# Reworked input loads and DRAM-bounce transpose: unsplit loads for tile 0, per-half events in `to_features`, and the PE transpose for tile 2's `l3`

A Trainium2 kernel in raw Bass, reviewed for correctness before it was run.

## The reference

~~~python
import numpy as np
import jax
import jax.numpy as jnp
def _softmax(x, axis=-1):
    return jax.nn.softmax(x, axis=axis)
def _gelu(x):
    return jax.nn.gelu(x, approximate=True)
def _silu(x):
    return jax.nn.silu(x)
def _sigmoid(x):
    return jax.nn.sigmoid(x)
def _layernorm(x, axis=-1, eps=1e-05):
    m = jnp.mean(x, axis=axis, keepdims=True)
    v = jnp.var(x, axis=axis, keepdims=True)
    return (x - m) / jnp.sqrt(v + eps)
def _scatter_add(tgt, idx, src, axis=0):
    return tgt.at[idx].add(src)
def _segment_sum(src, seg, n):
    return jax.ops.segment_sum(src, seg, n)
kernel_name = 'mk_sandwich_d1_jaxref_r8_631e5f'
def setup_inputs(seed: int=0):
    np.random.seed(seed)
    _w = jnp.asarray
    def _L0_attn_setup():
        import jax, jax.numpy as jnp
        import numpy as np
        B, N, E, HD = (4, 256, 256, 128)
        E2 = 2 * E
        EPS = 1e-06
        key = jax.random.key(seed)
        ks = jax.random.split(key, 7)
        s = 0.02
        return {'x': jax.random.normal(ks[0], (B, N, E), dtype=jnp.float32), 'Wq1': jax.random.normal(ks[1], (E, HD), dtype=jnp.float32) * s, 'Wq2': jax.random.normal(ks[2], (HD, E2), dtype=jnp.float32) * s, 'Wk1': jax.random.normal(ks[3], (E, HD), dtype=jnp.float32) * s, 'Wk2': jax.random.normal(ks[4], (HD, E2), dtype=jnp.float32) * s, 'Wv': jax.random.normal(ks[5], (E, E2), dtype=jnp.float32) * s, 'Wo': jax.random.normal(ks[6], (E2, E), dtype=jnp.float32) * s, 'norm_w': jnp.ones((E2,), dtype=jnp.float32)}
    _L0_attn_in = _L0_attn_setup()
    def _L0_ffn_setup():
        import jax, jax.numpy as jnp
        import numpy as np
        N_BLOCKS = 6
        DIM = 256
        HIDDEN = 4 * DIM
        LN_EPS = 1e-05
        W_SCALE = 0.02
        def _block(x, w1, b1, w2, b2):
            h = jax.nn.gelu(jnp.einsum('bsd,hd->bsh', x, w1) + b1, approximate=False)
            return jnp.einsum('bsh,dh->bsd', h, w2) + b2 + x
        def _layernorm(x, g, b):
            mu = jnp.mean(x, axis=-1, keepdims=True)
            var = jnp.mean(jnp.square(x - mu), axis=-1, keepdims=True)
            return (x - mu) * jax.lax.rsqrt(var + LN_EPS) * g + b
        key = jax.random.key(seed)
        ks = jax.random.split(key, 4)
        x = jax.random.normal(ks[0], (4, 256, DIM), dtype=jnp.float32)
        W1 = jax.random.normal(ks[1], (N_BLOCKS, HIDDEN, DIM), dtype=jnp.float32) * W_SCALE
        B1 = jnp.zeros((N_BLOCKS, HIDDEN), dtype=jnp.float32)
        W2 = jax.random.normal(ks[2], (N_BLOCKS, DIM, HIDDEN), dtype=jnp.float32) * W_SCALE
        B2 = jnp.zeros((N_BLOCKS, DIM), dtype=jnp.float32)
        LN_G = jnp.ones((N_BLOCKS - 1, DIM), dtype=jnp.float32)
        LN_B = jnp.zeros((N_BLOCKS - 1, DIM), dtype=jnp.float32)
        return {'x': x, 'W1': W1, 'B1': B1, 'W2': W2, 'B2': B2, 'LN_G': LN_G, 'LN_B': LN_B}
    _L0_ffn_in = _L0_ffn_setup()
    _d = {'L0_attn_x': _L0_attn_in['x'], 'L0_attn_Wq1': _L0_attn_in['Wq1'], 'L0_attn_Wq2': _L0_attn_in['Wq2'], 'L0_attn_Wk1': _L0_attn_in['Wk1'], 'L0_attn_Wk2': _L0_attn_in['Wk2'], 'L0_attn_Wv': _L0_attn_in['Wv'], 'L0_attn_Wo': _L0_attn_in['Wo'], 'L0_attn_norm_w': _L0_attn_in['norm_w'], 'L0_ffn_W1': _L0_ffn_in['W1'], 'L0_ffn_B1': _L0_ffn_in['B1'], 'L0_ffn_W2': _L0_ffn_in['W2'], 'L0_ffn_B2': _L0_ffn_in['B2'], 'L0_ffn_LN_G': _L0_ffn_in['LN_G'], 'L0_ffn_LN_B': _L0_ffn_in['LN_B']}
    _x0 = _d['L0_attn_x']
    _d['L0_attn_x'] = jax.random.normal(jax.random.fold_in(jax.random.key(seed), 1), (4, 512, 256), dtype=_x0.dtype)
    del _x0
    return _d
def reference(L0_attn_x, L0_attn_Wq1, L0_attn_Wq2, L0_attn_Wk1, L0_attn_Wk2, L0_attn_Wv, L0_attn_Wo, L0_attn_norm_w, L0_ffn_W1, L0_ffn_B1, L0_ffn_W2, L0_ffn_B2, L0_ffn_LN_G, L0_ffn_LN_B):
    def _L0_attn_ref(x, Wq1, Wq2, Wk1, Wk2, Wv, Wo, norm_w):
        import jax, jax.numpy as jnp
        import numpy as np
        B, N, E, HD = (4, 256, 256, 128)
        E2 = 2 * E
        EPS = 1e-06
        q = jax.nn.silu(x @ Wq1 @ Wq2)
        log_f_raw = x @ Wk1 @ Wk2
        v = x @ Wv
        f = jax.nn.sigmoid(log_f_raw)
        log_f = jax.nn.log_sigmoid(f)
        a = jnp.exp(log_f)
        k = 1.0 - a
        def combine(c1, c2):
            a1, b1 = c1
            a2, b2 = c2
            return (a1 * a2, a2 * b1 + b2)
        _, h = jax.lax.associative_scan(combine, (a, k * v), axis=1)
        out = q * h
        out = out * jax.lax.rsqrt(jnp.mean(out * out, axis=-1, keepdims=True) + EPS)
        out = out * norm_w
        return out @ Wo
    def _L0_ffn_ref(x, W1, B1, W2, B2, LN_G, LN_B):
        import jax, jax.numpy as jnp
        import numpy as np
        N_BLOCKS = 6
        DIM = 256
        HIDDEN = 4 * DIM
        LN_EPS = 1e-05
        W_SCALE = 0.02
        def _block(x, w1, b1, w2, b2):
            h = jax.nn.gelu(jnp.einsum('bsd,hd->bsh', x, w1) + b1, approximate=False)
            return jnp.einsum('bsh,dh->bsd', h, w2) + b2 + x
        def _layernorm(x, g, b):
            mu = jnp.mean(x, axis=-1, keepdims=True)
            var = jnp.mean(jnp.square(x - mu), axis=-1, keepdims=True)
            return (x - mu) * jax.lax.rsqrt(var + LN_EPS) * g + b
        for i in range(N_BLOCKS):
            x = _block(x, W1[i], B1[i], W2[i], B2[i])
            if i < N_BLOCKS - 1:
                x = _layernorm(x, LN_G[i], LN_B[i])
        return x
    x = L0_attn_x
    x = x + _layernorm(_L0_attn_ref(_layernorm(x, axis=-1), L0_attn_Wq1, L0_attn_Wq2, L0_attn_Wk1, L0_attn_Wk2, L0_attn_Wv, L0_attn_Wo, L0_attn_norm_w), axis=-1)
    x = x + _layernorm(_L0_ffn_ref(_layernorm(x, axis=-1), L0_ffn_W1, L0_ffn_B1, L0_ffn_W2, L0_ffn_B2, L0_ffn_LN_G, L0_ffn_LN_B), axis=-1)
    return x
_drawn_inputs = setup_inputs
def setup_inputs(seed=0):
    import zlib
    import numpy as np
    out = dict(_drawn_inputs(seed))
    spreads = {'L0_attn_norm_w': (1.0, 0.2),
     'L0_ffn_B1': (0.0, 0.1),
     'L0_ffn_B2': (0.0, 0.1),
     'L0_ffn_LN_G': (1.0, 0.2),
     'L0_ffn_LN_B': (0.0, 0.1)}
    factors = {'L0_attn_Wk1': 6.352, 'L0_attn_Wk2': 6.374}
    for name, (base, spread) in spreads.items():
        noise = np.random.default_rng([zlib.crc32(name.encode()), seed]).standard_normal(out[name].shape)
        drawn = base * np.exp(spread * noise) if base else spread * noise
        out[name] = jnp.asarray(drawn.astype(out[name].dtype))
    for name, factor in factors.items():
        out[name] = (out[name] * factor).astype(out[name].dtype)
    return out
~~~

## The kernel before

This version passed the check below.

Parts that the change does not touch are left out, as marked.

~~~python
import numpy as np
import concourse.bass as bass
from concourse import mybir
from contextlib import ExitStack
NT = 4
NB = 6
SPIN = 13
TAIL = 3
TOK = 512
LAG = 3
RING = 4
EARLY = 2
XR = 4
HR = 4
SR = 2
EPS_LN = 1e-5
EPS_RMS = 1e-6
A_AT = [0.0, 20.4, 55.5, 91.9]
A_LONG = [22.0, 31.5, 43.7, 43.1]
F_AT = 50.01
W_AT = 10.46
F_MIX = 5.97
F_STEP = 2.62
LASTS = {"sync": 0.45, "scalar": 0.62, "vector": 0.68, "gpsimd": 1.3, "tensor": 1.52,
         "_st": 0.41, "_mv": 0.16, "_nm": 0.6, "_rs": 1.05, "_ve": 0.22, "_ng": 0.22, "_nb": 0.22, "ms": 0.16,
         "turn": 0.6, "turned": 0.6, "zk": 0.84, "zq": 0.84, "rms": 0.6, "proj": 1.6, "ua": 1.07, "u": 0.62,
         "t1": 0.6, "t2": 0.72, "a": 0.73, "scan": 1.28, "olo": 0.69, "wp_lo": 1.32, "o": 0.68, "ssum": 1.36,
         "f_rs": 0.75, "f_nm": 0.41, "x1": 0.8, "ghi": 0.7, "gf": 0.66,
         "wp_hi": 1.06, "wv_hi": 1.06, "wo_hi": 1.06, "wq1_hi": 0.42, "wk1_hi": 0.42,
         "wq2_lo": 1.45, "wk2_lo": 1.45, "wv_lo": 2.4, "wo_lo": 2.4, "wq1_lo": 0.42, "wk1_lo": 0.8,
         "wo_scaled": 1.9, "wo_sum": 1.15, "wo_mean": 0.16, "bias": 0.23, "nw": 0.22,
         "sum1": 1.45, "sum2": 1.45, "mu": 0.27, "va": 0.27, "vae": 0.16, "rsd": 2.92, "nn": 0.74, "y": 0.74,
         "ft": 0.38, "pre": 0.4, "end": 0.52, "part": 0.52, "z_vs": 0.2, "z_ng": 0.2, "z_ct": 0.47, "z_rs": 0.55, "eps": 0.1, "fin0": 0.41, "fin1": 0.75,
         "mhalf": 0.1, "quarter": 0.1, "half": 0.1, "one": 0.06, "warm": 2.9, "gelu_in": 1.6, "idle_in": 0.53, "spin": 5.3, "up_a": 0.39, "up_z": 0.39, "up_b": 0.39, "up_c": 0.39, "up_d": 0.39, "up_e": 0.39}
FREE = {"sync": 0.0, "scalar": 0.11, "vector": 0.09, "gpsimd": 0.05, "tensor": 0.16}
HOP = 0.07
LAND = 2.1
RATE = 2.4e5
def arrange(queues, ring_free, slot_free, moved):
# ... lines 40 to 47 left out
    def kept(who):
        if who[0] != "mm1":
            return shut
        last = who[1] == 4 * NB - 1
# ... lines 52 to 56 left out
    def free(places, freed_by, but=()):
        found = None
        for i, who in enumerate(places):
            if i in but:
                continue
# ... lines 62 to 70 left out
    def start(e, o):
        t = clock[e]
        for w in o[2]:
# ... lines 74 to 76 left out
            elif w[0] == "ring":
# ... lines 78 to 80 left out
                t = max(t, f[0])
                if w[1][0] == "turn" and w[1][1:3] not in slot_of:
                    f = free(slots, slot_free)
                    if f is None:
                        return None
            elif w[0] == "slot":
                if w[1:] not in slot_of:
                    return None
            elif w[0] == "give":
                f = free(slots, slot_free)
                if f is None:
# ... lines 92 to 151 left out
def sandwich(nc, x, wq1, wk1, wq2, wk2, wv, wo, nw, w1, b1, w2, b2, lng, lnb, ident_in, out):
    f32 = mybir.dt.float32
    f32r = mybir.dt.float32r
    ALU = mybir.AluOpType
    ACT = mybir.ActivationFunctionType
    ctx = ExitStack()
    with ctx:
        def sb(name, shape, dt=f32):
            return ctx.enter_context(nc.sbuf_tensor(name, shape, dt))
        X = sb("X", [128, NT, 4, 256])
        R = sb("R", [128, NT, 4, 256])
        XH = sb("XH", [128, XR, 2, TOK], f32r)
        XL = sb("XL", [128, XR, 2, TOK], f32r)
        WH = sb("WH", [128, 2, 4096], f32r)
        WL = sb("WL", [128, 2, 4096], f32r)
        STG = sb("STG", [128, SR, 1024])
        HH = sb("HH", [128, HR, TOK], f32r)
        HL = sb("HL", [128, HR, TOK], f32r)
        BS = sb("BS", [128, NB * 2])
        LG = sb("LG", [128, NB * 2 - 2])
        LB = sb("LB", [128, NB * 2 - 2])
        SA = sb("SA", [128, TOK])
        TB = sb("TB", [128, TOK])
        MB = sb("MB", [128, 2, TOK])
# ... lines 176 to 179 left out
        MU = sb("MU", [128, 16])
        VS = sb("VS", [128, 16])
        VN = sb("VN", [128, 16])
        RN = sb("RN", [128, 16])
        FB = sb("FB", [128, TOK])
        AB = sb("AB", [128, 2, TOK])
        KB = sb("KB", [128, 2, TOK])
        QB = sb("QB", [128, 4, TOK])
        SB = sb("SB", [128, 4, TOK])
        UH = sb("UH", [128, 2, TOK], f32r)
        UL = sb("UL", [128, 2, TOK], f32r)
        OH = sb("OH", [128, 2, TOK], f32r)
        OL = sb("OL", [128, 2, TOK], f32r)
        B1 = sb("B1", [128, NB * 8])
        NW = sb("NW", [128, 4])
        ID = sb("ID", [128, 128])
        ONE = sb("ONE", [128, 1])
        WARM = sb("WARM", [128, 1])
        QU = sb("QU", [128, 1])
        MH = sb("MH", [128, 16])
        ST = sb("ST", [128, NT, 4, 6])
        MV = sb("MV", [128, NT, 4, 2])
        VE = sb("VE", [128, NT, 4])
        RS = sb("RS", [128, NT, 4])
        MS = sb("MS", [128, NT, 4])
        NM = sb("NM", [128, NT, 4])
        NBS = sb("NBS", [128, NT, 4])
        HALF = sb("HALF", [128, 1])
        EPS = sb("EPS", [128, 1])
        BK = [ctx.enter_context(nc.psum_tensor(f"BK{i}", [128, TOK], f32)) for i in range(8)]
        PA = [BK[6], BK[7]]
        ACC = [[BK[4], BK[5]], [BK[6], BK[7]]]
        TURNS = nc.dram_tensor("turns", (3, TOK, 256), f32, kind="Internal").ap()
        FEATS = nc.dram_tensor("feats", (2, 2, 32, 2048), f32, kind="Internal").ap()
        SUMS = nc.dram_tensor("sums", (4 * NB, 2, 128, 16), f32, kind="Internal").ap()
        queues = {e: [] for e in ("sync", "scalar", "vector", "gpsimd", "tensor")}
        sems, place = {}, {}
        ring_free, slot_free = {}, {}
        bank_of, slot_of, moved = {}, {}, {}
        def op(engine, key, waits, emit, done=None, step=1):
            queues[engine].append((key, len(queues[engine]), waits, emit, done, step))
        def product(key, waits, emit, done, freed):
            ring_free[done] = freed
            op("tensor", key, [*waits, ("ring", done)], lambda e: emit(e, bank_of[done]), done)
        def load(key, dst, src, name, waits=(), engine="sync"):
            moved[name] = 4 * int(np.prod(dst.shape))
            op(engine, key, waits, lambda e: e.dma_start(dst, src), name, 16)
        AW = {"q1": 0, "k1": 256, "q2": 512, "k2": 1024, "v": 1536, "o": 2560}
        raw = {"q1": R[:, 3, 0, :], "k1": R[:, 3, 1, :],
               "q2": R[:, 3, 2:4, :].rearrange("p a n -> p (a n)"),
               "k2": R[:, 2, 0:2, :].rearrange("p a n -> p (a n)"),
               "v": R[:, 1, :, :].rearrange("p a n -> p (a n)"),
               "o": STG[:, 0, :]}
        size = {"q1": 256, "k1": 256, "q2": 512, "k2": 512, "v": 1024, "o": 1024}
        srcs = {"q1": wq1, "k1": wk1, "q2": wq2, "k2": wk2, "v": wv, "o": wo}
        for c in range(4):
            for h, queue in enumerate(("sync", "scalar")):
                rows = slice(64 * h, 64 * h + 64)
                load(-100 + 0.5 * c, X[rows, 0, c, :], x[0][rows, c, :], (f"ldx0{c}{queue}",), engine=queue)
        for w, key in (("q1", -97), ("k1", -96), ("q2", -93), ("k2", -92), ("v", -91)):
            load(key, raw[w], srcs[w], ("ldw_" + w,))
        load(-97.5, ID[:, :], ident_in, ("ldid",), engine="scalar")
        for t in range(1, NT):
            load(-80 + t, X[:, t, :, :], x[t], (f"ldx{t}",))
        load(-85, NW[:, :], nw, ("ldnw",))
        load(-84, raw["o"], srcs["o"], ("ldw_o",))
        load(-70, B1[:, :], b1, ("ldb1",))
        load(-69, BS[:, :], b2, ("ldb2",))
        load(-68, LG[:, :], lng, ("ldlg",))
        load(-67, LB[:, :], lnb, ("ldlb",))
        op("vector", -100, [], lambda e: e.memset(ONE[:, :], 1.0), ("one",))
        op("gpsimd", -100, [], lambda e: e.memset(MH[:, :], -0.5), ("mhalf",))
        op("gpsimd", -99, [], lambda e: e.memset(QU[:, :], 0.25), ("quarter",))
        op("gpsimd", 60, [], lambda e: e.memset(EPS[:, :], EPS_LN), ("eps",))
# ... lines 254 to 269 left out
        for w, key in (("q1", -60), ("k1", -11.5), ("q2", -12.6), ("k2", -12.4), ("v", -12.2)):
            a, early = AW[w], w in ("q1", "k1")
            split(-59 if w == "k1" else key, raw[w], WH[:, 1, a:a + size[w]], WL[:, 1, a:a + size[w]], "w" + w, [("ldw_" + w,)],
                  hi_waits=[("after", ("xhi", "l1", 0, 1))] if w in ("k2", "v") else [],
                  lo_waits=[("f_nm", c) for c in range(4)] + ([("after", ("xlo", "l1", 0, 1))] if w == "k1" else []), lo_engine="vector" if early else "gpsimd")
        op("gpsimd", -2, [("ldw_o",), ("nw",)],
# ... lines 276 to 284 left out
        for p in range(1, 1 + 4 * NB):
# ... lines 286 to 288 left out
            else:
                key = f_key(32 * (b - 1)) + 12.0 + 14.0 * i
                if b == 1:
                    key = A_AT[3] + A_LONG[3] + 8.0 + 12.0 * i
            slot = p % SR
            freed = []
            if p >= SR:
                prev = p - SR
                freed = [("wo_lo",)] if prev == 0 else [("wp_lo", prev, 0), ("wp_lo", prev, 1)]
            load(key - 12 if b else -60 + i, STG[:, slot, :], src, (f"ldp{slot}", p), freed)
            if b == 0:
                free = []
# ... lines 301 to 313 left out
        op("gpsimd", 5.0, [("ldb2",), ("ldlb",)],
           lambda e: e.tensor_tensor(BS[:, 2:], BS[:, 2:], LB[:, :], ALU.add), ("bias",))
        def feat(t, k):
            return R[:, t, :, k * 128:(k + 1) * 128]
        def by_chunk(ap):
            return ap.rearrange("p (c m) -> p c m", c=4)
        def stats(key, name, t, src, ready, gap=0.0):
# ... lines 321 to 347 left out
        def first_norm(K, src, ready):
# ... lines 349 to 364 left out
            for h in range(2):
                ev = ("turn", "l1", 0, h)
                def both(ap):
                    return ap.rearrange("p (k m) -> p k m", k=2)
                def tr(e, bank, h=h):
# ... lines 370 to 373 left out
                    return m
                product(K + 4 + 2 * h, [("f_nm", 2 * h), ("f_nm", 2 * h + 1), ("ldid",)], tr, ev, ("xlo", "l1", 0, h))
                part = slice(256 * h, 256 * h + 256)
                op("scalar", K + 4.5 + 2 * h, [ev, ("slot", "l1", 0)],
                   lambda e, ev=ev, part=part: e.activation(XH[:, slot_of["l1", 0], :, part], both(bank_of[ev][:, :]),
                                                            ACT.Copy), ("xhi", "l1", 0, h))
                op("vector", K + 5 + 2 * h, [("xhi", "l1", 0, h), ("slot", "l1", 0)],
                   lambda e, ev=ev, part=part: e.tensor_tensor(XL[:, slot_of["l1", 0], :, part], both(bank_of[ev][:, :]),
                                                               XH[:, slot_of["l1", 0], :, part].bitcast(f32),
                                                               ALU.subtract), ("xlo", "l1", 0, h))
        def first_up(K, q):
            w = ("q1", "k1")[q]
            half, ev = ("up_a", 0, q), ("up_z", 0, q)
            def some(what, h, first=False, last=False):
                part = slice(256 * h, 256 * h + 256)
                def emit(e, bank=None):
                    bank = bank_of[half] if bank is None else bank
# ... lines 391 to 396 left out
                return emit
            product(K, [("xhi", "l1", 0, 0), (f"w{w}_hi",), *([("after", ("up_z", 0, 0))] if q else [])], some("hh", 0, True), half, ("ulo", 0, q))
            op("tensor", K + 0.3, [("xhi", "l1", 0, 1), ("after", half)], some("hh", 1), ("up_b", q))
            op("tensor", K + 0.4, [("xlo", "l1", 0, 0), ("after", half)], some("hl", 0), ("up_c", q))
            op("tensor", K + 0.5, [(f"w{w}_lo",), ("after", half)], some("lh", 0), ("up_d", q))
            op("tensor", K + 0.6, [(f"w{w}_lo",), ("after", ("up_b", q))], some("lh", 1), ("up_e", q))
            op("tensor", K + 0.7, [("xlo", "l1", 0, 1), *(("after", (f"up_{x}", q)) for x in "bcde")],
               some("hl", 1, last=True), ev)
        def turn(key, name, t, ready, last_use, gap=1.2):
            slot_free[name, t] = last_use
            for k in range(2):
                def tr(e, bank, k=k):
                    for c in range(4):
                        m = e.transpose(bank[:, c * 128:(c + 1) * 128], R[:, t, c, k * 128:(k + 1) * 128], ID[:, :])
                    return m
                ev = ("turn", name, t, k)
                product(key + gap * k, [*ready, ("ldid",)], tr, ev, ("xlo", name, t, k))
                op("scalar", key + gap * k + 0.8, [ev, ("slot", name, t)],
                   lambda e, k=k, ev=ev: e.activation(XH[:, slot_of[name, t], k, :], bank_of[ev][:, :], ACT.Copy),
                   ("xhi", name, t, k))
                if name == "l3":
                    op("scalar", key + gap * k + 1.3, [ev, ("after", ("xhi", name, t, k))],
                       lambda e, k=k, ev=ev: e.activation(feat(t, k), by_chunk(bank_of[ev][:, :]), ACT.Copy),
                       ("xn", t, k))
                op("vector", key + gap * k + 1.5,
                   [("xhi", name, t, k), ("slot", name, t)] + ([("xn", t, k)] if name == "l3" else []),
                   lambda e, k=k, ev=ev: e.tensor_tensor(XL[:, slot_of[name, t], k, :], bank_of[ev][:, :],
                                                         XH[:, slot_of[name, t], k, :].bitcast(f32), ALU.subtract),
                   ("xlo", name, t, k))
        def to_features(key, name, t, place, tmp, ready, last_use, free):
            slot_free[name, t] = last_use
            swapped, moved_out, back = f"sw{place}", f"out{place}", f"back{place}"
            rows = FEATS[place].rearrange("k j (b c m) -> k j (b c) m", b=4, c=4)
            for k in range(2):
                op("vector", key + 0.7 * k, [*ready, *free],
                   lambda e, k=k: e.transpose(tmp[k].rearrange("p (b c i) -> p b c i", b=4, c=4),
                                              feat(t, k).rearrange("p c (b j) -> p b c j", b=4)), (swapped, k))
                for g in range(4):
                    load(key + 1 + 0.7 * k + 0.1 * g, rows[k, :, :, 32 * g:32 * g + 32],
                         tmp[k][32 * g:32 * g + 32].rearrange("j (b i) -> j b i", i=32), (moved_out, k, g), [(swapped, k)])
            for k in range(2):
                for b in range(4):
                    load(key + 6 + 0.7 * k + 0.1 * b, feat(t, k)[32 * b:32 * b + 32],
                         FEATS[place, k][:, 512 * b:512 * b + 512].rearrange("j (c m) -> j c m", c=4), (back, k, b),
                         [(moved_out, 1, 3)])
            for k in range(2):
                op("scalar", key + 11 + 0.8 * k, [(back, 1, 3), ("slot" if k else "give", name, t)],
                   lambda e, k=k: e.activation(by_chunk(XH[:, slot_of[name, t], k, :]), feat(t, k), ACT.Copy),
                   ("xhi", name, t, k))
                op("vector", key + 12 + 0.8 * k, [("xhi", name, t, k)],
                   lambda e, k=k: e.tensor_tensor(by_chunk(XL[:, slot_of[name, t], k, :]), feat(t, k),
                                                  by_chunk(XH[:, slot_of[name, t], k, :].bitcast(f32)), ALU.subtract),
                   ("xlo", name, t, k))
        def xt(name, t, k):
            return XH[:, slot_of[name, t], k, :], XL[:, slot_of[name, t], k, :]
        def mm3(e, dst, pairs, first=True, last=True, fresh=None):
            todo = []
            for (sh, sl), (mh, ml) in pairs:
                todo += [(sl, mh), (sh, ml), (sh, mh)]
            for i, (s, m) in enumerate(todo):
                r = e.matmul(dst, s, m, start=first and i == 0, stop=last and i == len(todo) - 1)
            return r
        def w_att(name, a, n):
            a += AW[name]
            return WH[:, 1, a:a + n], WL[:, 1, a:a + n]
        for t in range(NT):
            A, LONG = A_AT[t], A_LONG[t]
            def x_of(c, t=t):
                return X[:, t, c, :]
            def p_of(c):
                return PA[c // 2][:, (c % 2) * 256:(c % 2) * 256 + 256]
            x_in = (lambda c: [(f"ldx0{c}sync",), (f"ldx0{c}scalar",)]) if t == 0 else (lambda c, t=t: [(f"ldx{t}",)])
            raw_done = {0: [], 1: [("wv_lo",)], 2: [("wk2_lo",)], 3: [("wq1_lo",), ("wk1_lo",), ("wq2_lo",)]}[t]
            if t == 0:
                first_norm(A - 16, x_of, x_in)
            else:
                stats(A - 16, "l1", t, x_of, x_in, 0.5)
                norm(A - (20 if t == NT - 1 else 11), "l1", t, R[:, t], x_of, 0.5, raw_done)
                if t == NT - 1:
                    to_features(A - 16, "l1", t, 0, [SA[:, :], TB[:, :]], [("l1_nm", t, c) for c in range(4)], ("v", t, 3), [])
                else:
                    turn(A - 7.5, "l1", t, [("l1_nm", t, c) for c in range(4)], ("v", t, 3))
            for q in range(2):
                w = ("q1", "k1")[q]
# ... lines 481 to 495 left out
                else:
                    product(A - 3 + q, [("xhi", "l1", t, k) for k in range(2)] + [(f"w{w}_lo",)], up_hi, half, ("ulo", t, q))
                    op("tensor", A - 2.9 + q, [("xlo", "l1", t, k) for k in range(2)] + [("after", half)], up_lo, ev)
                ufree = [] if t < 1 else [("zq" if q == 0 else "zk", t - 1, 3)]
# ... lines 500 to 515 left out
            for m in range(4):
                M = A + 2.0 + (LONG - 2) / 4 * m
                i = 4 * t + m
                p = i % 2
                def before(name, d=2, i=i):
                    return [(name, (i - d) // 4, (i - d) % 4)] if i >= d else []
                zk, v = ("zk", t, m), ("v", t, m)
                product(M, [("ulo", t, 1), ("wk2_lo",)],
                        lambda e, bank, m=m: mm3(e, bank[:, :], [(w_att("k2", 128 * m, 128), (UH[:, 1, :], UL[:, 1, :]))]),
                        zk, ("t1", t, m))
                product(M + 1.0, [("xlo", "l1", t, 1), ("wv_lo",), ("after", zk)],
                        lambda e, bank, m=m, t=t: mm3(e, bank[:, :], [(w_att("v", 512 * k + 128 * m, 128), xt("l1", t, k))
                                                                      for k in range(2)]),
                        v, ("osq", t, m))
                ab, kb, qb, hb = AB[:, p, :], KB[:, p, :], QB[:, m, :], SB[:, m, :]
                last = "a" if i <= 8 else "t2"
                if t < 2:
                    op("scalar", M + 1.0, [zk, *before(last, 1)],
                       lambda e, zk=zk: e.activation(FB[:, :], bank_of[zk][:, :], ACT.Sigmoid), ("t1", t, m))
                    op("scalar", M + 1.7, [("t1", t, m), *before("scan")],
                       lambda e, ab=ab: e.activation(ab, FB[:, :], ACT.Sigmoid), ("a", t, m))
                else:
                    op("scalar", M + 1.0, [zk, *before(last, 1)],
                       lambda e, zk=zk: e.activation(FB[:, :], bank_of[zk][:, :], ACT.Tanh, scale=0.5), ("t1", t, m))
                    op("scalar", M + 1.7, [("t1", t, m), ("quarter",), *before("kv"), *before("a")],
                       lambda e, kb=kb: e.activation(kb, FB[:, :], ACT.Tanh, scale=0.25, bias=QU[:, :]), ("t2", t, m))
                    op("scalar", M + 2.4, [("t2", t, m), ("half",), *before("scan")],
                       lambda e, ab=ab, kb=kb: e.activation(ab, kb, ACT.Identity, scale=0.5, bias=HALF[:, :]), ("a", t, m))
                op("vector", M + 3.3, [v, ("a" if t < 2 else "t2", t, m)],
                   lambda e, kb=ab if t < 2 else kb, v=v: e.scalar_tensor_tensor(bank_of[v][:, :], kb, -1.0, bank_of[v][:, :],
                                                                ALU.add, ALU.mult), ("kv", t, m))
                op("vector", M + 4.8, [("kv", t, m), ("a", t, m)],
                   lambda e, ab=ab, v=v: e.tensor_tensor_scan(bank_of[v][:, :], ab, bank_of[v][:, :], 0.0,
                                                              ALU.mult, ALU.add), ("scan", t, m))
                op("vector", M + 6.0, [("scan", t, m), ("q", t, m)],
                   lambda e, qb=qb, v=v: e.tensor_tensor(bank_of[v][:, :], qb, bank_of[v][:, :], ALU.mult), ("o", t, m))
                op("scalar", M + 7.4, [("o", t, m), *before("proj")],
                   lambda e, v=v, p=p: e.activation(OH[:, p, :], bank_of[v][:, :], ACT.Copy), ("ohi", t, m))
                op("scalar", M + 9.0, [("olo", t, m)] + ([("rms", t - 1)] if t else []),
                   lambda e, v=v, hb=hb: e.activation(hb, bank_of[v][:, :], ACT.Square), ("osq", t, m))
                op("vector", M + 8.1, [("o", t, m), ("ohi", t, m), *before("proj")],
                   lambda e, v=v, p=p: e.tensor_tensor(OL[:, p, :], bank_of[v][:, :], OH[:, p, :].bitcast(f32), ALU.subtract),
                   ("olo", t, m))
                def proj(e, p=p, m=m):
                    wh, wl = w_att("o", 256 * m, 256)
                    for c in range(4):
                        oh, ol = (h[:, p, c * 128:(c + 1) * 128] for h in (OH, OL))
                        dst = PA[c // 2][:, (c % 2) * 256:(c % 2) * 256 + 256]
                        for i, (s, w) in enumerate(((ol, wh), (oh, wl), (oh, wh))):
                            r = e.matmul(dst, s, w, start=(m == 0 and c % 2 == 0 and i == 0),
                                         stop=(m == 3 and i == 2), skip_group_check=True)
                    return r
                op("tensor", M + 8.8, [("olo", t, m), ("ohi", t, m), ("wo_lo",)]
                   + ([("after", ("proj", t, m - 1))] if m else [("l2_nm", t - 1, c) for c in range(4)] if t else []), proj, ("proj", t, m))
            for m in range(1, 4):
                op("gpsimd", A + 2.0 + (LONG - 2) / 4 * m + 8.6,
                   [("osq", t, m), ("osq", t, 0) if m == 1 else ("ssum", t, m - 1)],
                   lambda e, m=m: e.tensor_tensor(SB[:, 0, :], SB[:, 0, :], SB[:, m, :], ALU.add), ("ssum", t, m))
            def rms(e, bank):
                for c in range(4):
# ... lines 576 to 578 left out
            Z = M + 9.5
            product(Z, [("ssum", t, 3), ("one",)], rms, ("rms", t), ("ms", t))
            op("vector", Z + 0.3, [("rms", t)],
               lambda e, t=t: e.tensor_scalar(MS[:, t, :], bank_of["rms", t][:, 0:4], EPS_LN / 512, (4 if t < 2 else 16) * EPS_RMS * EPS_LN,
                                              ALU.mult, ALU.add), ("ms", t))
            stats(Z + 1, "l2", t, p_of, lambda c, t=t: [("proj", t, m) for m in range(4)], 0.4)
            norm(Z + 4.5, "l2", t, R[:, t], p_of, 0.3, [("turn", "l1", t, k) for k in range(2)] if t < NT - 1 else [("xlo", "l1", t, k) for k in range(2)])
            for c in range(4):
                op("gpsimd", Z + 5.5 + 0.6 * c, [("l2_nm", t, c)],
                   lambda e, t=t, c=c: e.tensor_tensor(X[:, t, c, :], X[:, t, c, :], R[:, t, c, :], ALU.add),
                   ("x1", t, c))
            stats(Z + 7, "l3", t, x_of, lambda c, t=t: [("x1", t, c)], 0.4)
            norm(Z + 11.5, "l3", t, R[:, t], x_of, 0.3, [("x1", t, c) for c in range(4)])
            if t == 2:
                to_features(Z + 13, "l3", t, 1, [MB[:, k, :] for k in range(2)], [("l3_nm", t, c) for c in range(4)], ("mm1", t, 7), [])
            else:
                turn(Z + 13, "l3", t, [("l3_nm", t, c) for c in range(4)], ("mm1", t, 7))
        def gather(key, n, s, part, whole, ready, free):
            put = (f"put{s + 1}", n)
            load(key, SUMS[n, s], part, put, [ready])
            src = SUMS[n, s].rearrange("(g q) b -> q g b", g=4)
            for h in range(4):
                load(key + 2.5 + 0.1 * h, whole[32 * h:32 * h + 32], src, (f"got{s + 1}", n, h), [put, *free])
        def layer_norm(E, n, b, t):
            p, name = n % 2, f"f{b}"
            def before(*names):
                return [(x[:-1], n - 1, 1) if x in ("nn1", "ctr1") else (x, n - 1) for x in names if n]
            op("gpsimd", E + 1.5, [("y", n, 0), ("y", n, 1), *before("tr2"), *([("out0", 1, 3)] if n == 0 else [])],
               lambda e: e.tensor_tensor(by_chunk(SA[:, :]), feat(t, 0), feat(t, 1), ALU.add), ("sum1", n))
            op("vector", E + 3.2, [("sum1", n), *before("red2"), *([("out0", 1, 3)] if n == 0 else [])], lambda e: e.transpose(TB[:, :], SA[:, :]), ("tr1", n))
            op("vector", E + 3.9, [("tr1", n)],
               lambda e: e.tensor_reduce(P1[:, p, :], TB[:, :].rearrange("p (b f) -> p b f", f=32),
                                         mybir.AxisListType.X, ALU.add), ("red1", n))
            gather(E + 4.8, n, 0, P1[:, p, :], G1[:, p], ("red1", n), before("tot1"))
            op("vector", E + 9.8, [("got1", n, 3), *before("mub")],
               lambda e: e.tensor_reduce(MU[:, :], G1[:, p].rearrange("p g b -> p b g"), mybir.AxisListType.X, ALU.add),
               ("tot1", n))
            op("vector", E + 10.2, [("tot1", n), *before("ctr1"), *([("out1", 1, 3)] if n == 0 else [])],
               lambda e: e.transpose(MB[:, 0, :].rearrange("p (b f) -> p b f", f=32),
                                     MU[:, :].unsqueeze(2).to_broadcast([128, 16, 32])), ("mub", n))
            for k in range(2):
                op("vector", E + 11 + 0.7 * k, [("mub", n)],
                   lambda e, k=k: e.scalar_tensor_tensor(feat(t, k), by_chunk(MB[:, 0, :]), -1.0 / 256, feat(t, k),
                                                         ALU.mult, ALU.add), ("ctr", n, k))
                op("scalar", E + 12 + 0.7 * k, [("ctr", n, k), ("red1", n) if k else ("tr1", n)],
                   lambda e, k=k: e.activation(by_chunk((SA, TB)[k][:, :]), feat(t, k), ACT.Square), ("sqr", n, k))
            op("gpsimd", E + 13.5, [("sqr", n, 0), ("sqr", n, 1)],
               lambda e: e.tensor_tensor(SA[:, :], SA[:, :], TB[:, :], ALU.add), ("sum2", n))
            op("vector", E + 15.2, [("sum2", n)], lambda e: e.transpose(TB[:, :], SA[:, :]), ("tr2", n))
            op("vector", E + 15.9, [("tr2", n)],
               lambda e: e.tensor_reduce(P2[:, p, :], TB[:, :].rearrange("p (b f) -> p b f", f=32),
                                         mybir.AxisListType.X, ALU.add), ("red2", n))
            gather(E + 16.8, n, 1, P2[:, p, :], G2[:, p], ("red2", n), before("tot2"))
            op("vector", E + 21.8, [("got2", n, 3), *before("vae")],
               lambda e: e.tensor_reduce(VS[:, :], G2[:, p].rearrange("p g b -> p b g"), mybir.AxisListType.X, ALU.add),
               ("tot2", n))
            op("vector", E + 22.1, [("tot2", n)] + before("rsd"),
               lambda e: e.tensor_scalar(VN[:, :], VS[:, :], 1.0 / 256, EPS_LN, ALU.mult, ALU.add), ("vae", n))
            op("gpsimd", E + 22.5, [("vae", n), ("mhalf",)] + before("rsb"),
               lambda e: e.tensor_tensor(RN[:, :], VN[:, :], MH[:, :], ALU.pow), ("rsd", n))
            op("vector", E + 25.5, [("rsd", n), *before("nn1"), *([("out1", 1, 3)] if n == 0 else [])],
               lambda e: e.transpose(MB[:, 1, :].rearrange("p (b f) -> p b f", f=32),
                                     RN[:, :].unsqueeze(2).to_broadcast([128, 16, 32])), ("rsb", n))
            slot_free[name, t] = ("mm1", n + 4, 7)
            for k in range(2):
                g, s = LG[:, 2 * b + k:2 * b + k + 1], LB[:, 2 * b + k:2 * b + k + 1]
                op("vector", E + 26.2 + 0.7 * k, [("rsb", n), ("ldlg",), ("sqr", n, k)],
                   lambda e, k=k, g=g: e.scalar_tensor_tensor(feat(t, k), feat(t, k), g, by_chunk(MB[:, 1, :]),
                                                              ALU.mult, ALU.mult), ("nn", n, k))
                op("scalar", E + 27 + 0.7 * k, [("nn", n, k), ("ldlb",), ("slot" if k else "give", name, t)],
                   lambda e, k=k, s=s: e.activation(by_chunk(XH[:, slot_of[name, t], k, :]), feat(t, k),
                                                    ACT.Identity, bias=s), ("xhi", name, t, k))
                op("vector", E + 27.8 + 0.7 * k, [("xhi", name, t, k)],
                   lambda e, k=k, s=s: e.scalar_tensor_tensor(
                       by_chunk(XL[:, slot_of[name, t], k, :]), feat(t, k), s,
                       by_chunk(XH[:, slot_of[name, t], k, :].bitcast(f32)), ALU.add, ALU.subtract),
                   ("xlo", name, t, k))
        END = [ACC[0][0], ACC[0][1], BK[RING - 2], BK[RING - 1]]
        ends = []
        def to_tokens(key, who, place, t, tmp, ready):
            rows = TURNS[place].rearrange("(b j) f -> j b f", j=32)
            for k in range(2):
                op("vector", key + 0.7 * k, ready(k), lambda e, k=k: e.transpose(by_chunk(tmp[k]), feat(t, k)), ("swap", *who, k))
                for g in range(4):
                    a = 128 * k + 32 * g
                    load(key + 1 + 0.7 * k + 0.1 * g, rows[:, :, a:a + 32],
                         tmp[k][32 * g:32 * g + 32].rearrange("j (b i) -> j b i", i=32), (f"away{place}", k, g), [("swap", *who, k)])
            load(key + 6, R[:, t, :, :], TURNS[place].rearrange("(c p) f -> p c f", c=4), ("tokens", *who),
                 [(f"away{place}", 1, 3)])
        def inject(K, n, t, b):
            for k in range(2):
                op("scalar", K - 12 + 0.7 * k, [("xlo", f"f{b - 1}", t, k), ("bias",), ("ldb2",)],
                   lambda e, k=k: e.activation(feat(t, k), feat(t, k), ACT.Identity,
                                               bias=BS[:, 2 * b + k:2 * b + k + 1]), ("res", k))
            to_tokens(K - 10, ("last",), 2, t, [QB[:, k, :] for k in range(2)],
# ... lines 674 to 678 left out
        def last_tile(E, n, t, b):
            steps = []
            weights = [("wp_lo", 3 + 4 * b + i, h) for i in range(2) for h in range(2)]
            before = ("mm2", n, 7 - TAIL)
            for j, c in [(5, 0), (6, 0), (5, 1), (7, 0), (6, 1), (7, 1)] + [(j, c) for c in (2, 3) for j in (5, 6, 7)]:
                ev = ("end", c) if j == 7 else ("part", j, c)
                op("tensor", E - 2.4 + 0.36 * len(steps), [("hlo", n, j), ("ghi", n, j), *weights, ("after", before)],
                   lambda e, j=j, c=c: ends[j](e, chunks=(c,)), ev)
                steps.append(ev)
                before = ev
            for c in range(4):
                K = E + 1.4 * c
# ... lines 691 to 709 left out
        for n in range(4 * NB):
# ... lines 711 to 713 left out
            for j in range(8):
                g = 8 * n + j
                K = f_key(g)
# ... lines 717 to 719 left out
                if j == 0:
                    steps2 = []
                def mm1(e, bank, b=b, t=t, j=j, src=src):
                    return mm3(e, bank[:, :], [((WH[:, b % 2, 1024 * k + 128 * j:1024 * k + 128 * j + 128],
                                                 WL[:, b % 2, 1024 * k + 128 * j:1024 * k + 128 * j + 128]),
# ... lines 725 to 769 left out
            E = f_key(8 * n + 7 + LAG) + 3.0
# ... lines 771 to 788 left out
            for c in range(4):
# ... lines 790 to 793 left out
                K = E + 2 + 1.3 * c
# ... lines 795 to 830 left out
        for e, q in order.items():
            for key, _, waits, emit, done, step in q:
# ... lines 833 to 835 left out
                if s not in sems:
                    sems[s] = [ctx.enter_context(nc.semaphore("s_" + s)), 0]
# ... lines 838 to 871 left out
def kernel(**inputs):
# ... lines 873 to 894 left out
    for name, v in feat.items():
        v = np.ascontiguousarray(v)
        arrays[f"in_{name}"] = v
        args.append(nc.dram_tensor(f"in_{name}", v.shape, mybir.dt.from_np(v.dtype), kind="ExternalInput").ap())
    out = nc.dram_tensor("out_0", (4, 128, 4, 256), mybir.dt.float32, kind="ExternalOutput").ap()
# ... lines 900 to 904 left out
~~~

## The change

The DRAM-bounced transpose of tile 3's first norm is pipelined by halves. Each 128-feature half has its own outgoing and returning events, so half 0 can come back and be split into high and low parts while half 1 is still in flight. Tile 2's third norm goes back to the TensorEngine `turn` like the other tiles, which drops the second `FEATS` place and its guards on `MB`. Tile 0's input is loaded as four whole chunks alternating between the sync and scalar queues, the identity moves to sync, and one scheduler duration is retuned.

~~~diff
--- before.py
+++ after.py
@@ -23,9 +23,9 @@
 F_STEP = 2.62
 LASTS = {"sync": 0.45, "scalar": 0.62, "vector": 0.68, "gpsimd": 1.3, "tensor": 1.52,
          "_st": 0.41, "_mv": 0.16, "_nm": 0.6, "_rs": 1.05, "_ve": 0.22, "_ng": 0.22, "_nb": 0.22, "ms": 0.16,
          "turn": 0.6, "turned": 0.6, "zk": 0.84, "zq": 0.84, "rms": 0.6, "proj": 1.6, "ua": 1.07, "u": 0.62,
-         "t1": 0.6, "t2": 0.72, "a": 0.73, "scan": 1.28, "olo": 0.69, "wp_lo": 1.32, "o": 0.68, "ssum": 1.36,
+         "t1": 0.6, "t2": 0.72, "a": 0.7, "scan": 1.28, "olo": 0.69, "wp_lo": 1.32, "o": 0.68, "ssum": 1.36,
          "f_rs": 0.75, "f_nm": 0.41, "x1": 0.8, "ghi": 0.7, "gf": 0.66,
          "wp_hi": 1.06, "wv_hi": 1.06, "wo_hi": 1.06, "wq1_hi": 0.42, "wk1_hi": 0.42,
          "wq2_lo": 1.45, "wk2_lo": 1.45, "wv_lo": 2.4, "wo_lo": 2.4, "wq1_lo": 0.42, "wk1_lo": 0.8,
          "wo_scaled": 1.9, "wo_sum": 1.15, "wo_mean": 0.16, "bias": 0.23, "nw": 0.22,
@@ -209,9 +209,9 @@
         BK = [ctx.enter_context(nc.psum_tensor(f"BK{i}", [128, TOK], f32)) for i in range(8)]
         PA = [BK[6], BK[7]]
         ACC = [[BK[4], BK[5]], [BK[6], BK[7]]]
         TURNS = nc.dram_tensor("turns", (3, TOK, 256), f32, kind="Internal").ap()
-        FEATS = nc.dram_tensor("feats", (2, 2, 32, 2048), f32, kind="Internal").ap()
+        FEATS = nc.dram_tensor("feats", (1, 2, 32, 2048), f32, kind="Internal").ap()
         SUMS = nc.dram_tensor("sums", (4 * NB, 2, 128, 16), f32, kind="Internal").ap()
         queues = {e: [] for e in ("sync", "scalar", "vector", "gpsimd", "tensor")}
         sems, place = {}, {}
         ring_free, slot_free = {}, {}
@@ -232,14 +232,13 @@
                "o": STG[:, 0, :]}
         size = {"q1": 256, "k1": 256, "q2": 512, "k2": 512, "v": 1024, "o": 1024}
         srcs = {"q1": wq1, "k1": wk1, "q2": wq2, "k2": wk2, "v": wv, "o": wo}
         for c in range(4):
-            for h, queue in enumerate(("sync", "scalar")):
-                rows = slice(64 * h, 64 * h + 64)
-                load(-100 + 0.5 * c, X[rows, 0, c, :], x[0][rows, c, :], (f"ldx0{c}{queue}",), engine=queue)
+            load(-100 + c, X[:, 0, c, :], x[0][:, c, :], (f"ldx0{c}",),
+                 engine="sync" if c % 2 == 0 else "scalar")
         for w, key in (("q1", -97), ("k1", -96), ("q2", -93), ("k2", -92), ("v", -91)):
             load(key, raw[w], srcs[w], ("ldw_" + w,))
-        load(-97.5, ID[:, :], ident_in, ("ldid",), engine="scalar")
+        load(-95, ID[:, :], ident_in, ("ldid",))
         for t in range(1, NT):
             load(-80 + t, X[:, t, :, :], x[t], (f"ldx{t}",))
         load(-85, NW[:, :], nw, ("ldnw",))
         load(-84, raw["o"], srcs["o"], ("ldw_o",))
@@ -432,19 +431,19 @@
                    lambda e, k=k: e.transpose(tmp[k].rearrange("p (b c i) -> p b c i", b=4, c=4),
                                               feat(t, k).rearrange("p c (b j) -> p b c j", b=4)), (swapped, k))
                 for g in range(4):
                     load(key + 1 + 0.7 * k + 0.1 * g, rows[k, :, :, 32 * g:32 * g + 32],
-                         tmp[k][32 * g:32 * g + 32].rearrange("j (b i) -> j b i", i=32), (moved_out, k, g), [(swapped, k)])
+                         tmp[k][32 * g:32 * g + 32].rearrange("j (b i) -> j b i", i=32), (f"{moved_out}{k}", g), [(swapped, k)])
             for k in range(2):
                 for b in range(4):
-                    load(key + 6 + 0.7 * k + 0.1 * b, feat(t, k)[32 * b:32 * b + 32],
-                         FEATS[place, k][:, 512 * b:512 * b + 512].rearrange("j (c m) -> j c m", c=4), (back, k, b),
-                         [(moved_out, 1, 3)])
+                    load(key + 4 + 3 * k + 0.1 * b, feat(t, k)[32 * b:32 * b + 32],
+                         FEATS[place, k][:, 512 * b:512 * b + 512].rearrange("j (c m) -> j c m", c=4), (f"{back}{k}", b),
+                         [(f"{moved_out}{k}", 3)])
             for k in range(2):
-                op("scalar", key + 11 + 0.8 * k, [(back, 1, 3), ("slot" if k else "give", name, t)],
+                op("scalar", key + 9 + 2 * k, [(f"{back}{k}", 3), ("slot" if k else "give", name, t)],
                    lambda e, k=k: e.activation(by_chunk(XH[:, slot_of[name, t], k, :]), feat(t, k), ACT.Copy),
                    ("xhi", name, t, k))
-                op("vector", key + 12 + 0.8 * k, [("xhi", name, t, k)],
+                op("vector", key + 10 + 2 * k, [("xhi", name, t, k)],
                    lambda e, k=k: e.tensor_tensor(by_chunk(XL[:, slot_of[name, t], k, :]), feat(t, k),
                                                   by_chunk(XH[:, slot_of[name, t], k, :].bitcast(f32)), ALU.subtract),
                    ("xlo", name, t, k))
         def xt(name, t, k):
@@ -464,9 +463,9 @@
             def x_of(c, t=t):
                 return X[:, t, c, :]
             def p_of(c):
                 return PA[c // 2][:, (c % 2) * 256:(c % 2) * 256 + 256]
-            x_in = (lambda c: [(f"ldx0{c}sync",), (f"ldx0{c}scalar",)]) if t == 0 else (lambda c, t=t: [(f"ldx{t}",)])
+            x_in = (lambda c: [(f"ldx0{c}",)]) if t == 0 else (lambda c, t=t: [(f"ldx{t}",)])
             raw_done = {0: [], 1: [("wv_lo",)], 2: [("wk2_lo",)], 3: [("wq1_lo",), ("wk1_lo",), ("wq2_lo",)]}[t]
             if t == 0:
                 first_norm(A - 16, x_of, x_in)
             else:
@@ -588,12 +587,9 @@
                    lambda e, t=t, c=c: e.tensor_tensor(X[:, t, c, :], X[:, t, c, :], R[:, t, c, :], ALU.add),
                    ("x1", t, c))
             stats(Z + 7, "l3", t, x_of, lambda c, t=t: [("x1", t, c)], 0.4)
             norm(Z + 11.5, "l3", t, R[:, t], x_of, 0.3, [("x1", t, c) for c in range(4)])
-            if t == 2:
-                to_features(Z + 13, "l3", t, 1, [MB[:, k, :] for k in range(2)], [("l3_nm", t, c) for c in range(4)], ("mm1", t, 7), [])
-            else:
-                turn(Z + 13, "l3", t, [("l3_nm", t, c) for c in range(4)], ("mm1", t, 7))
+            turn(Z + 13, "l3", t, [("l3_nm", t, c) for c in range(4)], ("mm1", t, 7))
         def gather(key, n, s, part, whole, ready, free):
             put = (f"put{s + 1}", n)
             load(key, SUMS[n, s], part, put, [ready])
             src = SUMS[n, s].rearrange("(g q) b -> q g b", g=4)
@@ -602,19 +598,19 @@
         def layer_norm(E, n, b, t):
             p, name = n % 2, f"f{b}"
             def before(*names):
                 return [(x[:-1], n - 1, 1) if x in ("nn1", "ctr1") else (x, n - 1) for x in names if n]
-            op("gpsimd", E + 1.5, [("y", n, 0), ("y", n, 1), *before("tr2"), *([("out0", 1, 3)] if n == 0 else [])],
+            op("gpsimd", E + 1.5, [("y", n, 0), ("y", n, 1), *before("tr2"), *([("out01", 3)] if n == 0 else [])],
                lambda e: e.tensor_tensor(by_chunk(SA[:, :]), feat(t, 0), feat(t, 1), ALU.add), ("sum1", n))
-            op("vector", E + 3.2, [("sum1", n), *before("red2"), *([("out0", 1, 3)] if n == 0 else [])], lambda e: e.transpose(TB[:, :], SA[:, :]), ("tr1", n))
+            op("vector", E + 3.2, [("sum1", n), *before("red2"), *([("out01", 3)] if n == 0 else [])], lambda e: e.transpose(TB[:, :], SA[:, :]), ("tr1", n))
             op("vector", E + 3.9, [("tr1", n)],
                lambda e: e.tensor_reduce(P1[:, p, :], TB[:, :].rearrange("p (b f) -> p b f", f=32),
                                          mybir.AxisListType.X, ALU.add), ("red1", n))
             gather(E + 4.8, n, 0, P1[:, p, :], G1[:, p], ("red1", n), before("tot1"))
             op("vector", E + 9.8, [("got1", n, 3), *before("mub")],
                lambda e: e.tensor_reduce(MU[:, :], G1[:, p].rearrange("p g b -> p b g"), mybir.AxisListType.X, ALU.add),
                ("tot1", n))
-            op("vector", E + 10.2, [("tot1", n), *before("ctr1"), *([("out1", 1, 3)] if n == 0 else [])],
+            op("vector", E + 10.2, [("tot1", n), *before("ctr1")],
                lambda e: e.transpose(MB[:, 0, :].rearrange("p (b f) -> p b f", f=32),
                                      MU[:, :].unsqueeze(2).to_broadcast([128, 16, 32])), ("mub", n))
             for k in range(2):
                 op("vector", E + 11 + 0.7 * k, [("mub", n)],
@@ -635,9 +631,9 @@
             op("vector", E + 22.1, [("tot2", n)] + before("rsd"),
                lambda e: e.tensor_scalar(VN[:, :], VS[:, :], 1.0 / 256, EPS_LN, ALU.mult, ALU.add), ("vae", n))
             op("gpsimd", E + 22.5, [("vae", n), ("mhalf",)] + before("rsb"),
                lambda e: e.tensor_tensor(RN[:, :], VN[:, :], MH[:, :], ALU.pow), ("rsd", n))
-            op("vector", E + 25.5, [("rsd", n), *before("nn1"), *([("out1", 1, 3)] if n == 0 else [])],
+            op("vector", E + 25.5, [("rsd", n), *before("nn1")],
                lambda e: e.transpose(MB[:, 1, :].rearrange("p (b f) -> p b f", f=32),
                                      RN[:, :].unsqueeze(2).to_broadcast([128, 16, 32])), ("rsb", n))
             slot_free[name, t] = ("mm1", n + 4, 7)
             for k in range(2):
~~~

## The check

The check is the build for the chip, then a run in the instruction-level simulator with its race detector on. The run must end, and the outputs must be finite and agree with the reference within bounds. The ways it can end:

A. it passes
B. a data race: two accesses to the same memory (SBUF, PSUM or DRAM) that nothing orders, a PSUM bank conflict among them
C. a semaphore race: a wait that different increments can meet, or an increment or clear that is not ordered with a wait and can change what the wait sees
D. deadlock or hang: instructions wait on each other for ever, whether the build finds the cycle, the simulator stops, or the run times out
E. NaN or inf turns up in an output or on the way
F. wrong values: finite, but they differ from the reference by more than the check allows
G. a read of memory that was never written or still holds another tile's data, or an access out of bounds
H. the build refuses the kernel: no space, an operand or instruction that the hardware rules do not allow, or a check of the builder such as low-precision accumulation
I. the chip stops the program with an error

## The review, before the run

**Event counts.** The visible code suggests one semaphore per event name, with a wait at the running count of the named event. `out0` had eight DMAs and a wait at 128. Now `out00` and `out01` have four each, so `(f"{moved_out}{k}", 3)` means 64, the full count. `back00` and `back01` are the same. All four DMAs of a half share one wait and have increasing keys, so index 3 should be issued last. The new names collide with no visible name: `ldx00`..`ldx03` differ from `ldx1`..`ldx3`. There are fewer semaphores than before.

**`FEATS` in DRAM.** Each return `b` reads columns written by all four `g`. It waits for all four writes of its own half. Halves use `FEATS[0, 0]` and `FEATS[0, 1]`, which are disjoint. Only `place` 0 is left, so the leading size 1 is enough.

**`feat(3, k)` overwritten by the return.** Its only earlier reader in this path is the vector transpose `(swapped, k)`. That is ordered by swap k, then out k, then back k. `xhi` 0 may now run beside back 1. These touch interleaved but disjoint columns. The old version already had unordered accesses of this kind: `xn` 0 against PE `turn` 1, and the two halves' returns against each other. A detector working on bounding ranges would have refused those.

**`XH`/`XL` slot.** Half 0 still takes `give` and half 1 `slot`, both on ScalarE. Half 1 cannot be placed before the slot exists. `xlo` waits for its `xhi`. The `l2` norm that rewrites `R[:, 3]` waits for both `xlo`, so for everything above.

**`SA`/`TB` reuse, the place that deserves least trust.** `sum1` of n = 0 writes `SA`, which is `tmp[0]` and is read by the `out00` DMAs. Its guard is now `("out01", 3)`, which counts only the DMAs that read `TB`. The old wait at 128 covered both. The Trainium skill's "DMA: Bandwidth & Descriptors" says completion is not FIFO per issuing engine, so I do not rest on `out01` implying `out00`.

Another path can order it, and one exists: `out00` → `back00` → `xhi l1 3 0` on ScalarE → `xlo` on VectorE and the tile-3 up products on PE. Keys put `to_features` at 91.9 − 16 = 75.9, `xlo` 0 near 86 and the up products at 89. If `f_key` steps by `F_MIX` from `F_AT`, the last mm2 of n = 0 is near 50 + 10 × 5.97 = 110. `y` and `sum1` then follow near 113. In PE order that mm2 comes after the tile-3 products, and `y` waits on it. The margin is over 20 µs of key, too much for local reordering. `gather` already relies on ordering carried through a DMA chain: `P1` is reused on the strength of put, got and `tot1`. `tr1` writes `TB` and waits for `out01` directly.

**`MB`.** Its only visible second user was place 1, now gone, so removing the `out1` guards from `mub` and `rsb` is right.

**Tile 2 `turn`.** This is the same code as tiles 0, 1 and 3. `xlo` waits for `xn`, so the residual is in place before mm1. The slot is taken about ten key units earlier. Around then the slots hold `l1` 3, `l3` 1 and `l3` 2, and `l3` 0 is freed by mm1 of n = 0. Four slots suffice, and the release events do not form a cycle.

**Loads.** Four full-partition loads cover `X[:, 0]`, and `x_in` uses the new names. `ldid` is still waited on by the visible transposes, whichever queue loads it. A hidden use of an old name would fail the build; none is visible.

**Scheduling constant and numerics.** `"a": 0.7` moves the scheduler's simulated time, by which `arrange` picks order and banks. The arithmetic is unchanged, and both transposes should give the same fp32 values.

Chances: A 0.83, B 0.08, C 0.01, D 0.03, E 0.01, F 0.01, G 0.01, H 0.02, I 0.00.

Forecast: A

## The result

The version passed the check.

## An earlier try

An earlier version of this change failed with a semaphore race:

~~~text
SemaphoreRace: SP (I-89) waits for semaphore $119 s_out0 >= 64, which can be met by SP (I-79) (incremented it to 16), SP (I-80) (incremented it to 32), SP (I-81) (incremented it to 48), SP (I-82) (incremented it to 64) and also by SP (I-84) (incremented it to 80), SP (I-85) (incremented it to 96), SP (I-86) (incremented it to 112), SP (I-87) (incremented it to 128): on hardware the wait may pass after either.
~~~

From that version to this one:

~~~diff
--- before.py
+++ after.py
@@ -426,26 +426,26 @@
             slot_free[name, t] = last_use
             swapped, moved_out, back = f"sw{place}", f"out{place}", f"back{place}"
             rows = FEATS[place].rearrange("k j (b c m) -> k j (b c) m", b=4, c=4)
             for k in range(2):
                 op("vector", key + 0.7 * k, [*ready, *free],
                    lambda e, k=k: e.transpose(tmp[k].rearrange("p (b c i) -> p b c i", b=4, c=4),
                                               feat(t, k).rearrange("p c (b j) -> p b c j", b=4)), (swapped, k))
                 for g in range(4):
                     load(key + 1 + 0.7 * k + 0.1 * g, rows[k, :, :, 32 * g:32 * g + 32],
-                         tmp[k][32 * g:32 * g + 32].rearrange("j (b i) -> j b i", i=32), (moved_out, k, g), [(swapped, k)])
+                         tmp[k][32 * g:32 * g + 32].rearrange("j (b i) -> j b i", i=32), (f"{moved_out}{k}", g), [(swapped, k)])
             for k in range(2):
                 for b in range(4):
                     load(key + 4 + 3 * k + 0.1 * b, feat(t, k)[32 * b:32 * b + 32],
-                         FEATS[place, k][:, 512 * b:512 * b + 512].rearrange("j (c m) -> j c m", c=4), (back, k, b),
-                         [(moved_out, k, 3)])
+                         FEATS[place, k][:, 512 * b:512 * b + 512].rearrange("j (c m) -> j c m", c=4), (f"{back}{k}", b),
+                         [(f"{moved_out}{k}", 3)])
             for k in range(2):
-                op("scalar", key + 9 + 2 * k, [(back, k, 3), ("slot" if k else "give", name, t)],
+                op("scalar", key + 9 + 2 * k, [(f"{back}{k}", 3), ("slot" if k else "give", name, t)],
                    lambda e, k=k: e.activation(by_chunk(XH[:, slot_of[name, t], k, :]), feat(t, k), ACT.Copy),
                    ("xhi", name, t, k))
                 op("vector", key + 10 + 2 * k, [("xhi", name, t, k)],
                    lambda e, k=k: e.tensor_tensor(by_chunk(XL[:, slot_of[name, t], k, :]), feat(t, k),
                                                   by_chunk(XH[:, slot_of[name, t], k, :].bitcast(f32)), ALU.subtract),
                    ("xlo", name, t, k))
         def xt(name, t, k):
             return XH[:, slot_of[name, t], k, :], XL[:, slot_of[name, t], k, :]
         def mm3(e, dst, pairs, first=True, last=True, fresh=None):
@@ -593,21 +593,21 @@
             put = (f"put{s + 1}", n)
             load(key, SUMS[n, s], part, put, [ready])
             src = SUMS[n, s].rearrange("(g q) b -> q g b", g=4)
             for h in range(4):
                 load(key + 2.5 + 0.1 * h, whole[32 * h:32 * h + 32], src, (f"got{s + 1}", n, h), [put, *free])
         def layer_norm(E, n, b, t):
             p, name = n % 2, f"f{b}"
             def before(*names):
                 return [(x[:-1], n - 1, 1) if x in ("nn1", "ctr1") else (x, n - 1) for x in names if n]
-            op("gpsimd", E + 1.5, [("y", n, 0), ("y", n, 1), *before("tr2"), *([("out0", 1, 3)] if n == 0 else [])],
+            op("gpsimd", E + 1.5, [("y", n, 0), ("y", n, 1), *before("tr2"), *([("out01", 3)] if n == 0 else [])],
                lambda e: e.tensor_tensor(by_chunk(SA[:, :]), feat(t, 0), feat(t, 1), ALU.add), ("sum1", n))
-            op("vector", E + 3.2, [("sum1", n), *before("red2"), *([("out0", 1, 3)] if n == 0 else [])], lambda e: e.transpose(TB[:, :], SA[:, :]), ("tr1", n))
+            op("vector", E + 3.2, [("sum1", n), *before("red2"), *([("out01", 3)] if n == 0 else [])], lambda e: e.transpose(TB[:, :], SA[:, :]), ("tr1", n))
             op("vector", E + 3.9, [("tr1", n)],
                lambda e: e.tensor_reduce(P1[:, p, :], TB[:, :].rearrange("p (b f) -> p b f", f=32),
                                          mybir.AxisListType.X, ALU.add), ("red1", n))
             gather(E + 4.8, n, 0, P1[:, p, :], G1[:, p], ("red1", n), before("tot1"))
             op("vector", E + 9.8, [("got1", n, 3), *before("mub")],
                lambda e: e.tensor_reduce(MU[:, :], G1[:, p].rearrange("p g b -> p b g"), mybir.AxisListType.X, ALU.add),
                ("tot1", n))
             op("vector", E + 10.2, [("tot1", n), *before("ctr1")],
                lambda e: e.transpose(MB[:, 0, :].rearrange("p (b f) -> p b f", f=32),
~~~

## Which parts matter

Each of these was run through the same check:

- the change without its part at lines 27 to 27 (from `"t1": 0.6, "t2": 0.72, "a": 0.73, "scan": 1.28, "olo": 0.69, "wp_lo": `) of the kernel before: passed the check
- the change without its part at lines 213 to 241 (from `FEATS = nc.dram_tensor("feats", (2, 2, 32, 2048), f32, kind="Internal"`) of the kernel before: was refused by the build ("AssertionError: [('sync', 76.9, ('out00', 0)), ('scalar', -12.4, ('wk2_hi',)), ('vector', -59.5, ('wq1_lo',)), ('gpsimd', -15.0, ('f_ve', 0)), ('tensor', -12.0, ('turn', 'l1', 0, 0))] /   line 897, in kernel: sandwich(nc, *args, out) /   line 818, in sandwich: order, banks, slots, prior = arrange(queues, ring_free, slot_free, moved)")
- the change without its part at lines 436 to 446 (from `tmp[k][32 * g:32 * g + 32].rearrange("j (b i) -> j b i", i=32), (moved`) of the kernel before: was refused by the build ("AssertionError: [('sync', 117.50999999999999, ('put1', 0)), ('scalar', 124.71, ('sqr', 0, 0)), ('vector', 115.91, ('tr1', 0)), ('gpsimd', 114.21, ('sum1', 0)), ('tensor', 187.45, ('mm1', 4, 0))] /   line 896, in kernel: sandwich(nc, *args, out) /   line 817, in sandwich: order, banks, slots, prior = arrange(queues, ring_free, slot_free, moved)")

## Why

**Two halves in flight, two semaphores.** The kernel before waited for `(moved_out, 1, 3)`, the last of eight outgoing DMAs. By the code that is a count of 128 on one semaphore, which only the whole set can reach.

The change lets half 0 return early, so it needs a wait for the first four only. The earlier try kept the single name and waited for `(moved_out, k, 3)`. It was refused: `s_out0 >= 64` could be met by I-79 to I-82 or by I-84 to I-87. The keys agree. With `key` = 91.9 − 16 = 75.9, half 0 goes out at 76.9 to 77.2 and half 1 at 77.6 to 77.9, while the first return is keyed 79.9. The ids show the same order: all eight come before the wait, I-89.

This version records `(f"{moved_out}{k}", g)` and waits for `(f"{moved_out}{k}", 3)`. The message shows that the first element of an event names its semaphore, so each half has its own. Four DMAs of 16 make 64, and 64 is now the full count. `(f"{back}{k}", 3)` has the same form. Whether the returns of the earlier try would also have been reported is not run, since the report names only the outgoing side.

**Names on both sides.** A wait for an event that nobody records stops `arrange`, and two runs show it. With the part at lines 213 to 241 left out, the loads record the old split names while `x_in` waits for `(f"ldx0{c}",)`. The build stops with gpsimd at `('f_ve', 0)` and tensor at `('turn', 'l1', 0, 0)`, which fits a first norm that never gets its input.

With the part at lines 436 to 446 left out, the outgoing DMAs record `out0` while `layer_norm` waits for `("out01", 3)`. The build stops with gpsimd at `('sum1', 0)`. In the full change both sides agree.

**`SA` in `sum1`.** `tmp[0]` is `SA`, read by the `out00` DMAs, yet of the outgoing DMAs `sum1` names only `("out01", 3)`, a semaphore that counts none of the `out00` DMAs. A longer path can carry the order: the half-0 returns wait for `("out00", 3)`, ScalarE's `xhi` waits for `("back00", 3)`, and VectorE's `xlo` waits for that `xhi`. For half 0 that `xhi` is keyed 84.9 and that `xlo` 85.9.

The third run prints `sum1` of `n` = 0 at 114.21. The race detector accepted the whole, so some ordering exists. The lines that tie `y` to this path are left out above, and no run isolates it. `TB` is covered directly, because `tr1` itself waits for `("out01", 3)`.

**`FEATS` and `MB`.** Place 0 is the only place left, so a leading size of 1 is enough. `FEATS[0, 0]` and `FEATS[0, 1]` are disjoint, and each return waits for all four writes of its own half. Place 1 was the visible second user of `MB`, so dropping the `out1` guards goes with removing that call. Keeping those guards without the call would leave waits that nothing records; that variant is not run.

**Tile 2.** It now calls the same `turn` as tiles 0, 1 and 3 for `l3`. The `xlo` op waits for `("xn", t, k)`, so the PSUM bank is released only after both ScalarE reads. That part was not run alone.

**The constant.** Leaving out the change of `"a"` from 0.73 to 0.7 also passed, so the result does not depend on it.

## On a chip

The Trainium skill, "DMA: Bandwidth & Descriptors", says that a DMA's 16 arrives as separate increments, so only a full count proves that data has landed; the code waits for the full 64 of each half, which fits that rule. No run on a chip is shown, so the indirect order that protects `SA`, the real DMA timing, and whether tile 2's PE transpose gives the same bits as the vector and DRAM path it replaces remain open there.

## The review in hindsight

The forecast was right. The deciding step was "`out00` and `out01` have four each, so `(f"{moved_out}{k}", 3)` means 64, the full count", the very point on which the earlier try failed.

The real gap is that the review checked the total without saying why the name had to be split. The same wait for 64 on one shared semaphore would have been ambiguous, because the keys issue half 1's DMAs before the first return. Naming that would have shown the risk to be a real one that the new names close.

The remark that a hidden use of an old name would fail the build is supported by both refused runs, in which a wait with no recorder stopped the build. The `SA` concern was worked out with sound numbers: `sum1` was put near 113 and the printed key is 114.21. The last link, from `y` back to the tile-3 path, rested on an assumed step of the keys and on PE order in lines left out above, and the pass does not single that link out.

## What to carry to other kernels

When one wait for a whole batch of DMAs becomes a wait for part of it, check which other increments of the same semaphore can arrive before that wait passes. If any can, give the part its own semaphore, or hold those increments back until the counted ones have landed or the wait has passed, and check that the wait equals the full count of the part and of all before it on that semaphore. When events are renamed, change every recorder and every waiter together, guards in distant functions included; in this kernel the two half-done renames that were run stopped the build with the first stuck op of each queue.
